# A change to a kernel

A Trainium2 kernel in Tile. Each change is traced through the code before it is run; then its result is given, and at the end why.

## The inputs

From the reference program:

~~~python
kernel_name = 'mk_sandwich_d1_jaxref_r4_2e9ffb'
_drawn_inputs = setup_inputs
def setup_inputs(seed: int=0):
    np.random.seed(seed)
    _w = jnp.asarray
    def _L0_attn_setup():
        import math
        import jax, jax.numpy as jnp
        import numpy as np
        N_HEADS = 16
        D_EMBED = 256
        key = jax.random.key(seed)
        ks = jax.random.split(key, 5)
        b, l, d = (2, 512, D_EMBED)
        return {'x': jax.random.normal(ks[0], (b, l, d), dtype=jnp.float32), 'w_in': jax.random.normal(ks[1], (3 * d, d), dtype=jnp.float32) * 0.02, 'b_in': jax.random.normal(ks[2], (3 * d,), dtype=jnp.float32) * 0.02, 'w_out': jax.random.normal(ks[3], (d, d), dtype=jnp.float32) * 0.02, 'b_out': jax.random.normal(ks[4], (d,), dtype=jnp.float32) * 0.02}
    _L0_attn_in = _L0_attn_setup()
    def _L0_ffn_setup():
        import jax, jax.numpy as jnp
        import numpy as np
        B, S, D, F, E, R = (4, 512, 256, 1024, 8, 4)
        key = jax.random.key(seed)
        ks = jax.random.split(key, 8)
        s_in = 1.0 / np.sqrt(D)
        s_ff = 1.0 / np.sqrt(F)
        return {'hidden_states': jax.random.normal(ks[0], (B, S, D), jnp.float32), 'gate_W': jax.random.normal(ks[1], (E, D), jnp.float32) * s_in, 'gate_b': jnp.zeros((E,), jnp.float32), 'wi_W': jax.random.normal(ks[2], (F, D), jnp.float32) * s_in, 'wi_b': jnp.zeros((F,), jnp.float32), 'wo_W': jax.random.normal(ks[3], (D, F), jnp.float32) * s_ff, 'wo_b': jnp.zeros((D,), jnp.float32), 'lora_A': jax.random.normal(ks[4], (E, R, D), jnp.float32) * s_in, 'lora_B': jax.random.normal(ks[5], (E, F, R), jnp.float32) * 0.02}
    _L0_ffn_in = _L0_ffn_setup()
    _d = {'L0_attn_x': _L0_attn_in['x'], 'L0_attn_w_in': _L0_attn_in['w_in'], 'L0_attn_b_in': _L0_attn_in['b_in'], 'L0_attn_w_out': _L0_attn_in['w_out'], 'L0_attn_b_out': _L0_attn_in['b_out'], 'L0_ffn_gate_W': _L0_ffn_in['gate_W'], 'L0_ffn_gate_b': _L0_ffn_in['gate_b'], 'L0_ffn_wi_W': _L0_ffn_in['wi_W'], 'L0_ffn_wi_b': _L0_ffn_in['wi_b'], 'L0_ffn_wo_W': _L0_ffn_in['wo_W'], 'L0_ffn_wo_b': _L0_ffn_in['wo_b'], 'L0_ffn_lora_A': _L0_ffn_in['lora_A'], 'L0_ffn_lora_B': _L0_ffn_in['lora_B']}
    _x0 = _d['L0_attn_x']
    _d['L0_attn_x'] = jax.random.normal(jax.random.fold_in(jax.random.key(seed), 1), (8, 512, 256), dtype=_x0.dtype)
    del _x0
    return _d
def setup_inputs(seed=0):
    import zlib
    import numpy as np
    out = dict(_drawn_inputs(seed))
    spreads = {'L0_ffn_gate_b': (0.0, 0.1), 'L0_ffn_wi_b': (0.0, 0.1), 'L0_ffn_wo_b': (0.0, 0.1)}
    factors = {}
    for name, (base, spread) in spreads.items():
        noise = np.random.default_rng([zlib.crc32(name.encode()), seed]).standard_normal(out[name].shape)
        drawn = base * np.exp(spread * noise) if base else spread * noise
        out[name] = jnp.asarray(drawn.astype(out[name].dtype))
    for name, factor in factors.items():
        out[name] = (out[name] * factor).astype(out[name].dtype)
    return out
~~~

## The kernel

This version passes the check below.

~~~python
from contextlib import ExitStack
import numpy as np
import concourse.bass as bass
import concourse.tile as tile
from concourse import mybir
from concourse._compat import with_exitstack
from concourse.masks import make_identity
F32 = mybir.dt.float32
F32R = mybir.dt.float32r
AF = mybir.ActivationFunctionType
ALU = mybir.AluOpType
AX = mybir.AxisListType
P = 128
H = 16
HD = 16
NE = 8
R = 4
EPS = 1e-5
SCALE = 0.25
@with_exitstack
def kernel_body(
    ctx: ExitStack,
    tc: tile.TileContext,
    x: bass.AP,
    wqk: bass.AP,
    bqk: bass.AP,
    wv: bass.AP,
    bv: bass.AP,
    wout: bass.AP,
    bout: bass.AP,
    wga: bass.AP,
    gb: bass.AP,
    wi: bass.AP,
    lb: bass.AP,
    low: bass.AP,
    wo: bass.AP,
    wob: bass.AP,
    out: bass.AP,
):
    nc = tc.nc
    B, L, D = x.shape
    NC = L // P
    ND = D // P
    F = wi.shape[2]
    NF = F // P
    NG = 2
    NP = 4
    GA = NE + NE * R
    KL = lb.shape[0]
    ER = NE * R
    const = ctx.enter_context(tc.tile_pool(name="const", bufs=1))
    io = ctx.enter_context(tc.tile_pool(name="io", bufs=3))
    work = ctx.enter_context(tc.tile_pool(name="work", bufs=2))
    unit = ctx.enter_context(tc.tile_pool(name="unit", bufs=2))
    small = ctx.enter_context(tc.tile_pool(name="small", bufs=2))
    ps_s = ctx.enter_context(tc.tile_pool(name="ps_s", bufs=3, space=bass.MemoryType.PSUM))
    ps_w = ctx.enter_context(tc.tile_pool(name="ps_w", bufs=2, space=bass.MemoryType.PSUM))
    def f32(t):
        return t.bitcast(F32)
    xts = {}
    def load_x(b):
        xts[b] = io.tile([P, NC, D], F32, tag="xt", name=f"xt_{b}")
        nc.sync.dma_start(out=xts[b], in_=x[b].rearrange("(p c) d -> p c d", c=NC))
    def split(hi, lo, src, eng):
        if eng is nc.gpsimd:
            eng.tensor_scalar(hi, src, 1.0, 0.0, ALU.mult, ALU.add)
        else:
            eng.tensor_copy(hi, src)
        eng.tensor_tensor(lo, src, f32(hi), ALU.subtract)
    def flat(t):
        n = len(t.shape) - 1
        if n == 1:
            return t
        names = "abcdef"[:n]
        return t.rearrange(f"p {' '.join(names)} -> p ({' '.join(names)})")
    def weight(name, src, eng, scale=None):
        hi = const.tile(list(src.shape), F32R, tag=f"{name}h", name=f"{name}h")
        lo = const.tile(list(src.shape), F32R, tag=f"{name}l", name=f"{name}l")
        fs, fh, fl = flat(src), flat(hi), flat(lo)
        n = fs.shape[1]
        for i in range(0, n, 1024):
            m = min(1024, n - i)
            t = work.tile([P, 1024], F32, tag="xn", name=f"{name}_{i}")
            nc.sync.dma_start(out=t[:, :m], in_=fs[:, i : i + m])
            split(fh[:, i : i + m], fl[:, i : i + m], t[:, :m], eng)
        return hi, lo
    def on_all_partitions(name, src):
        t = const.tile([P, src.shape[0]], F32, tag=name, name=name)
        nc.sync.dma_start(out=t, in_=src.partition_broadcast(P))
        return t
    load_x(0)
    wqk_h = const.tile([P, ND, 2, NG, P], F32R, tag="wqkh", name="wqkh")
    wqk_l = const.tile([P, ND, 2, NG, P], F32R, tag="wqkl", name="wqkl")
    wqk_f = work.tile([P, ND, 2, NG, P], F32, tag="xn", name="wqk_f")
    for dc in range(ND):
        nc.sync.dma_start(out=wqk_f[:, dc], in_=wqk[:, dc])
    bqk_sb = const.tile([P, 2, NG], F32, tag="bqk", name="bqk")
    nc.sync.dma_start(out=bqk_sb, in_=bqk)
    for dc in range(ND):
        q_f, k_f = flat(wqk_f[:, dc, 0]), flat(wqk_f[:, dc, 1])
        nc.vector.tensor_scalar(q_f, q_f, SCALE, None, ALU.mult)
        split(flat(wqk_h[:, dc]), flat(wqk_l[:, dc]), flat(wqk_f[:, dc]), nc.vector)
    nc.vector.tensor_scalar(bqk_sb[:, 0], bqk_sb[:, 0], SCALE, None, ALU.mult)
    ident = const.tile([P, P], F32, tag="ident", name="ident")
    make_identity(nc, ident)
    mhalf = const.tile([P, NC], F32, tag="mhalf", name="mhalf")
    nc.gpsimd.memset(mhalf, -0.5)
    rank = const.tile([P, NE], F32, tag="rank", name="rank")
    for e in range(NE):
        nc.gpsimd.memset(rank[:, e : e + 1], float(NE - e))
    wv_h, wv_l = weight("wv", wv, nc.gpsimd)
    bv_sb = on_all_partitions("bv", bv)
    load_x(1)
    late = {}
    def late_weights():
        late["wout"] = weight("wout", wout, nc.gpsimd)
        late["bout"] = on_all_partitions("bout", bout)
        yield
        t = work.tile([P, ND, GA], F32, tag="xn", name="wga_f")
        nc.sync.dma_start(out=t, in_=wga)
        wga_hl = const.tile([P, ND, 2, GA], F32R, tag="wga", name="wga")
        nc.vector.tensor_copy(wga_hl[:, :, 0], t)
        nc.vector.tensor_tensor(wga_hl[:, :, 1], t, f32(wga_hl[:, :, 0]), ALU.subtract)
        late["wga"] = wga_hl
        late["gb"] = on_all_partitions("gb", gb)
        yield
        t = work.tile([P, F], F32, tag="xn", name="lb_f")
        nc.sync.dma_start(out=t[:KL], in_=lb)
        low_sb = const.tile([P, 1], F32, tag="low", name="low")
        nc.sync.dma_start(out=low_sb[:KL], in_=low)
        lbs = const.tile([P, F], F32R, tag="lbs", name="lbs")
        hi = work.tile([P, F], F32R, tag="xn", name="lb_h")
        nc.vector.tensor_copy(hi[:KL], t[:KL])
        nc.vector.scalar_tensor_tensor(
            lbs[:KL], f32(hi[:KL]), low_sb[:KL], t[:KL], ALU.mult, ALU.add
        )
        late["lbs"] = lbs
        yield
        late["wi"] = weight("wi", wi, nc.gpsimd)
        yield
        late["wo"] = weight("wo", wo, nc.gpsimd)
        late["wob"] = on_all_partitions("wob", wob)
        yield
    axs_sb = []
    for i in range(2):
        t = const.tile([P, 2 * P], F32R, tag=f"axs{i}", name=f"axs{i}")
        nc.vector.memset(f32(t[3 * ER : 4 * ER]), 1.0)
        axs_sb.append(t)
    def split_ps(hi, lo, ps, how, bias=None, relu=False):
        func = AF.Relu if relu else AF.Identity
        kw = {} if bias is None else {"bias": bias}
        if how == "A":
            nc.scalar.activation(hi, ps, func, **kw)
            if relu:
                nc.vector.scalar_tensor_tensor(lo, ps, 0.0, f32(hi), ALU.max, ALU.subtract)
            elif bias is None:
                nc.vector.tensor_tensor(lo, ps, f32(hi), ALU.subtract)
            else:
                nc.vector.scalar_tensor_tensor(lo, ps, bias, f32(hi), ALU.add, ALU.subtract)
        else:
            full = work.tile(list(ps.shape), F32, tag="full", name="full", bufs=3)
            nc.scalar.activation(full, ps, func, **kw)
            nc.gpsimd.tensor_scalar(hi, full, 1.0, 0.0, ALU.mult, ALU.add)
            nc.gpsimd.tensor_tensor(lo, full, f32(hi), ALU.subtract)
    def layernorm(src, n, pool, tag, name):
        st = small.tile([P, NC, nc.vector.BN_STATS_DIM], F32, tag="st", name=f"st_{name}")
        mv = small.tile([P, NC, nc.vector.BN_AGGR_DIM], F32, tag="mv", name=f"mv_{name}")
        for c in range(n):
            nc.vector.bn_stats(st[:, c, :], src[:, c, :])
            nc.vector.bn_aggr(mv[:, c, :], st[:, c, :])
        yield
        nr = small.tile([P, 2, NC], F32, tag="nr", name=f"nr_{name}")
        nc.gpsimd.tensor_scalar(nr[:, 1, :n], mv[:, :n, 1], 1.0, EPS, ALU.mult, ALU.add)
        nc.gpsimd.tensor_tensor(nr[:, 1, :n], nr[:, 1, :n], mhalf[:, :n], ALU.pow)
        nc.gpsimd.tensor_scalar(nr[:, 0, :n], mv[:, :n, 0], -1.0, 0.0, ALU.mult, ALU.add)
        dst = pool.tile([P, n, D], F32, tag=tag, name=f"ln_{name}")
        for c in range(n):
            nc.gpsimd.tensor_scalar(
                dst[:, c, :], src[:, c, :], nr[:, 0, c : c + 1], nr[:, 1, c : c + 1],
                ALU.add, ALU.mult,
            )
        yield
        return dst
    def transposed(src, name):
        ps = ps_w.tile([P, ND, 2 * P], F32, tag="ps", name=f"pst_{name}")
        for dc in range(ND):
            for c in range(2):
                nc.tensor.transpose(
                    ps[:, dc, c * P : (c + 1) * P], src[:, c, dc * P : (dc + 1) * P], ident
                )
        return ps
    def three(ps, wh, wl, xh, xl, start=True, stop=True):
        terms = [
            (w, xx)
            for k in range(len(wh))
            for w, xx in ((wh[k], xh[k]), (wh[k], xl[k]), (wl[k], xh[k]))
        ]
        for i, (w, xx) in enumerate(terms):
            nc.tensor.matmul(
                ps, w, xx, start=start and i == 0, stop=stop and i == len(terms) - 1
            )
    state = [{} for _ in range(B)]
    def project(b):
        st = state[b]
        xn = yield from layernorm(xts[b], NC, work, "xn", f"x_{b}")
        xh = work.tile([P, ND, L], F32R, tag="xnh", name=f"xnh_{b}", bufs=1)
        xl = work.tile([P, ND, L], F32R, tag="xnl", name=f"xnl_{b}", bufs=1)
        for h in range(2):
            ps = transposed(xn[:, 2 * h : 2 * h + 2], f"xn_{b}_{h}")
            toks = slice(h * 2 * P, (h + 1) * 2 * P)
            split_ps(xh[:, :, toks], xl[:, :, toks], ps, HOW["xn"])
            yield
        xhs = [xh[:, dc, :] for dc in range(ND)]
        xls = [xl[:, dc, :] for dc in range(ND)]
        for g in range(NG):
            for t in range(2):
                ps = ps_w.tile([P, L], F32, tag="ps", name=f"psqk_{b}_{g}_{t}")
                three(
                    ps,
                    [wqk_h[:, dc, t, g, :] for dc in range(ND)],
                    [wqk_l[:, dc, t, g, :] for dc in range(ND)],
                    xhs, xls,
                )
                hl = work.tile([P, 2, L], F32R, tag="hl", name=f"hl_{b}_{g}_{t}")
                split_ps(
                    hl[:, 0, :], hl[:, 1, :], ps, HOW["qk"], bias=bqk_sb[:, t, g : g + 1]
                )
                rows = work.tile([P, NP, L], F32R, tag="rows", name=f"rows_{b}_{g}_{t}", bufs=4)
                for i in range(2 * NP):
                    head = f32(hl[HD * i : HD * (i + 1)])
                    for u in range(2):
                        src = (head[:, u : u + 1, :].to_broadcast([HD, 2, L]), head)[t]
                        r0 = 64 * (i % 2) + 32 * u
                        nc.sync.dma_start(
                            out=f32(rows[r0 : r0 + 32, i // 2, :]), in_=src
                        )
                st["qk"[t], g] = rows
                yield
        v = work.tile([P, NC, D], F32, tag="v", name=f"v_{b}")
        for c2 in range(NC // 2):
            ps = ps_w.tile([P, 2, D], F32, tag="ps", name=f"psv_{b}_{c2}")
            for i in range(2):
                cols = slice((2 * c2 + i) * P, (2 * c2 + i + 1) * P)
                three(
                    ps[:, i, :],
                    [a[:, cols] for a in xhs], [a[:, cols] for a in xls],
                    [wv_h[:, dc, :] for dc in range(ND)], [wv_l[:, dc, :] for dc in range(ND)],
                )
                yield
            nc.vector.tensor_tensor(
                v[:, 2 * c2 : 2 * c2 + 2, :], ps,
                bv_sb.unsqueeze(1).to_broadcast([P, 2, D]), ALU.add,
            )
        st["v"] = v
    def scores(b, order):
        st = state[b]
        if "esum" not in st:
            st["esum"] = work.tile([P, NC, H], F32, tag="esum", name=f"esum_{b}")
        esum = st["esum"]
        for g, c in order:
            q, k = st["q", g], st["k", g]
            for j in range(NP):
                sc = ps_s.tile([P, 2, L], F32, tag="sc", name=f"sc_{b}_{g}_{c}_{j}")
                for e in range(2):
                    r0 = 64 * e
                    nc.tensor.matmul(
                        sc[:, e, :],
                        q[r0 : r0 + 64, j, c * P : (c + 1) * P],
                        k[r0 : r0 + 64, j, :],
                        start=True, stop=True,
                    )
                nmax = small.tile([P, 2], F32, tag="nmax", name=f"nmax_{b}_{g}_{c}_{j}", bufs=6)
                nc.vector.tensor_reduce(nmax, sc, AX.X, ALU.max, negate=True)
                for e in range(2):
                    h = 8 * g + 2 * j + e
                    nc.scalar.activation(
                        sc[:, e, :], sc[:, e, :], AF.Exp, bias=nmax[:, e : e + 1],
                        accum_out=esum[:, c, h : h + 1],
                    )
                yield
    def attend_and_feed(b, half):
        st = state[b]
        name = f"{b}_{half}"
        cs = slice(2 * half, 2 * half + 2)
        esum, v = st["esum"][:, cs, :], st["v"][:, cs, :]
        asum = small.tile([P, 2, H], F32, tag="asum", name=f"asum_{name}")
        nc.vector.reciprocal(asum, esum)
        nc.vector.tensor_mul(asum, esum, asum)
        o = unit.tile([P, 2, D], F32, tag="o", name=f"o_{name}")
        nc.gpsimd.tensor_tensor(
            o.rearrange("p c (h d) -> p (c h) d", d=HD),
            v.rearrange("p c (h d) -> p (c h) d", d=HD),
            asum.rearrange("p c h -> p (c h)").unsqueeze(2).to_broadcast([P, 2 * H, HD]),
            ALU.mult,
        )
        yield
        ps = transposed(o, f"o_{name}")
        oh = unit.tile([P, ND, 2 * P], F32R, tag="oh", name=f"oh_{name}")
        ol = unit.tile([P, ND, 2 * P], F32R, tag="ol", name=f"ol_{name}")
        split_ps(flat(oh), flat(ol), flat(ps), HOW["o"])
        yield
        wout_h, wout_l = late["wout"]
        y = unit.tile([P, 2, D], F32, tag="y", name=f"y_{name}")
        ps = ps_w.tile([P, 2, D], F32, tag="ps", name=f"psy_{name}")
        for i in range(2):
            cols = slice(i * P, (i + 1) * P)
            three(
                ps[:, i, :],
                [oh[:, dc, cols] for dc in range(ND)],
                [ol[:, dc, cols] for dc in range(ND)],
                [wout_h[:, dc, :] for dc in range(ND)],
                [wout_l[:, dc, :] for dc in range(ND)],
            )
            yield
        nc.vector.tensor_tensor(
            y, ps, late["bout"].unsqueeze(1).to_broadcast([P, 2, D]), ALU.add
        )
        x1 = yield from layernorm(y, 2, unit, "x1", f"y_{name}")
        nc.gpsimd.tensor_tensor(x1, xts[b][:, cs], x1, ALU.add)
        yield
        x2 = yield from layernorm(x1, 2, unit, "x2", f"x1_{name}")
        ps = transposed(x2, f"x2_{name}")
        xh = unit.tile([P, ND, 2 * P], F32R, tag="x2h", name=f"x2h_{name}")
        xl = unit.tile([P, ND, 2 * P], F32R, tag="x2l", name=f"x2l_{name}")
        split_ps(flat(xh), flat(xl), flat(ps), HOW["x2"])
        yield
        wga_hl = late["wga"]
        psg = ps_w.tile([P, 2, 2, GA], F32, tag="ps", name=f"psg_{name}")
        for c in range(2):
            cols = slice(c * P, (c + 1) * P)
            for dc in range(ND):
                nc.tensor.matmul(
                    psg[:, c], xh[:, dc, cols], wga_hl[:, dc], start=(dc == 0), stop=False
                )
                nc.tensor.matmul(
                    psg[:, c, 0], xl[:, dc, cols], wga_hl[:, dc, 0],
                    start=False, stop=(dc == ND - 1),
                )
        yield
        ga = small.tile([P, 2, GA], F32, tag="ga", name=f"ga_{name}")
        nc.vector.tensor_reduce(ga, psg.rearrange("p c t m -> p c m t"), AX.X, ALU.add)
        lg = small.tile([P, 2, NE], F32, tag="lg", name=f"lg_{name}")
        nc.vector.tensor_add(
            lg, ga[:, :, :NE], late["gb"].unsqueeze(1).to_broadcast([P, 2, NE])
        )
        best = small.tile([P, 2], F32, tag="best", name=f"best_{name}")
        nc.vector.tensor_reduce(best, lg, AX.X, ALU.max)
        nc.vector.tensor_tensor(
            lg, lg, best.unsqueeze(2).to_broadcast([P, 2, NE]), ALU.is_equal
        )
        nc.vector.tensor_mul(lg, lg, rank.unsqueeze(1).to_broadcast([P, 2, NE]))
        first = small.tile([P, 2], F32, tag="first", name=f"first_{name}")
        nc.vector.tensor_reduce(first, lg, AX.X, ALU.max)
        nc.vector.tensor_tensor(
            lg, lg, first.unsqueeze(2).to_broadcast([P, 2, NE]), ALU.is_equal
        )
        ax = small.tile([P, 2, ER], F32, tag="ax", name=f"ax_{name}")
        nc.vector.tensor_tensor(
            ax.rearrange("p c (e r) -> p c e r", r=R),
            ga[:, :, NE:].rearrange("p c (e r) -> p c e r", r=R),
            lg.unsqueeze(3).to_broadcast([P, 2, NE, R]),
            ALU.mult,
        )
        ax3 = small.tile([P, 2, 3, ER], F32R, tag="ax3", name=f"ax3_{name}")
        nc.vector.tensor_copy(ax3[:, :, 0], ax)
        nc.vector.tensor_copy(ax3[:, :, 1], ax)
        nc.vector.tensor_tensor(ax3[:, :, 2], ax, f32(ax3[:, :, 0]), ALU.subtract)
        yield
        psa = ps_w.tile([P, 2 * P], F32, tag="ps", name=f"psa_{name}")
        for c in range(2):
            nc.tensor.transpose(
                psa[: 3 * ER, c * P : (c + 1) * P],
                f32(ax3[:, c]).rearrange("p t m -> p (t m)"), ident,
            )
        axs = axs_sb[half]
        nc.scalar.activation(axs[: 3 * ER], psa[: 3 * ER], AF.Copy)
        yield
        (wi_h, wi_l), (wo_h, wo_l), lbs = late["wi"], late["wo"], late["lbs"]
        hh, hl = [], []
        for f2 in range(NF // 2):
            ps = ps_w.tile([P, 2, 2 * P], F32, tag="ps", name=f"psh_{name}_{f2}")
            for i in range(2):
                fs = slice((2 * f2 + i) * P, (2 * f2 + i + 1) * P)
                three(
                    ps[:, i, :],
                    [wi_h[:, dc, fs] for dc in range(ND)],
                    [wi_l[:, dc, fs] for dc in range(ND)],
                    [xh[:, dc, :] for dc in range(ND)],
                    [xl[:, dc, :] for dc in range(ND)],
                    stop=False,
                )
                nc.tensor.matmul(ps[:, i, :], lbs[:KL, fs], axs[:KL], start=False, stop=True)
                yield
            a = work.tile([P, 2, 2 * P], F32R, tag="hTh", name=f"hTh_{name}_{f2}", bufs=5)
            c = work.tile([P, 2, 2 * P], F32R, tag="hTl", name=f"hTl_{name}_{f2}", bufs=5)
            split_ps(flat(a), flat(c), flat(ps), HOW["h"][f2], relu=True)
            for i in range(2):
                hh.append(a[:, i])
                hl.append(c[:, i])
        yield
        z = unit.tile([P, 2, D], F32, tag="z", name=f"z_{name}")
        ps = ps_w.tile([P, 2, D], F32, tag="ps", name=f"psz_{name}")
        for i in range(2):
            cols = slice(i * P, (i + 1) * P)
            for f0 in range(0, NF, 2):
                three(
                    ps[:, i, :],
                    [hh[f][:, cols] for f in range(f0, f0 + 2)],
                    [hl[f][:, cols] for f in range(f0, f0 + 2)],
                    [wo_h[:, f, :] for f in range(f0, f0 + 2)],
                    [wo_l[:, f, :] for f in range(f0, f0 + 2)],
                    start=(f0 == 0), stop=(f0 == NF - 2),
                )
                yield
        nc.vector.tensor_tensor(
            z, ps, late["wob"].unsqueeze(1).to_broadcast([P, 2, D]), ALU.add
        )
        res = yield from layernorm(z, 2, unit, "res", f"z_{name}")
        nc.gpsimd.tensor_tensor(res, x1, res, ALU.add)
        nc.sync.dma_start(
            out=out[b].rearrange("(p c) d -> p c d", c=NC)[:, cs], in_=res
        )
        yield
    per = NG * NC * NP
    streams = []
    def stream(steps, n, t0, t1):
        streams.append([steps, n, t0, t1, 0])
    def advance(t):
        for s in streams:
            steps, n, t0, t1, done = s
            while s[4] < n * min(1.0, (t - t0) / (t1 - t0)):
                s[4] += 1
                next(steps, None)
    units = []
    def unit_after(b, half):
        steps = attend_and_feed(b, half)
        units.append(steps)
        if len(units) > 2:
            for _ in units[-3]:
                pass
        yield from steps
    for _ in project(0):
        pass
    stream(late_weights(), 6, *[w for w in WIN["late"]])
    for b in range(B):
        t = per * b
        if b + 1 < B:
            stream(project(b + 1), 15, t + WIN["project"][0], t + WIN["project"][1])
        last = b == B - 1
        for half in range(2):
            w0, w1 = WIN["last" if last else "attend"][half]
            stream(unit_after(b, half), 34, t + w0, t + w1)
    for b in range(B):
        if b + 2 < B:
            load_x(b + 2)
        if b < B - 1:
            order = [(g, c) for g in range(NG) for c in range(NC)]
        else:
            order = [(g, c) for h in range(2) for g in range(NG) for c in range(2 * h, 2 * h + 2)]
        for i, _ in enumerate(scores(b, order)):
            advance(per * b + i + 1)
    for i in range(2 * per):
        advance(per * B + i)
    for s in streams:
        for _ in s[0]:
            pass
WIN = {
    "late": (0, 20),
    "project": (1, 28),
    "attend": ((32, 56), (40, 64)),
    "last": ((16, 33), (32, 52)),
}
HOW = {"xn": "A", "qk": "B", "o": "B", "x2": "A", "h": "BBBB"}
def _k_major(w):
    n, k = w.shape
    return w.T.reshape(k // P, P, n).transpose(1, 0, 2)
def _laid_out(L0_attn_x, L0_attn_w_in, L0_attn_b_in, L0_attn_w_out, L0_attn_b_out,
              L0_ffn_gate_W, L0_ffn_gate_b, L0_ffn_wi_W, L0_ffn_wi_b, L0_ffn_wo_W, L0_ffn_wo_b,
              L0_ffn_lora_A, L0_ffn_lora_B):
    D = L0_attn_x.shape[-1]
    F = L0_ffn_wi_W.shape[0]
    w_in = L0_attn_w_in.reshape(H, 3, HD, D)
    b_in = L0_attn_b_in.reshape(H, 3, HD)
    wqk = w_in[:, :2].swapaxes(0, 1)
    bqk = b_in[:, :2].swapaxes(0, 1).reshape(2, 2, P)
    lb = L0_ffn_lora_B.transpose(0, 2, 1).reshape(-1, F)
    low = np.zeros((3 * NE * R + 2, 1), np.float32)
    low[NE * R : 2 * NE * R] = -1
    low[-1] = -1
    return {
        "x": L0_attn_x,
        "wqk": _k_major(wqk.reshape(-1, D)).reshape(P, D // P, 2, 2, P),
        "bqk": bqk.transpose(2, 0, 1),
        "wv": _k_major(w_in[:, 2].reshape(-1, D)),
        "bv": b_in[:, 2].reshape(-1),
        "wout": _k_major(L0_attn_w_out),
        "bout": L0_attn_b_out,
        "wga": _k_major(np.concatenate([L0_ffn_gate_W, L0_ffn_lora_A.reshape(-1, D)])),
        "gb": L0_ffn_gate_b,
        "wi": _k_major(L0_ffn_wi_W),
        "lb": np.concatenate([lb, lb, lb, L0_ffn_wi_b[None], L0_ffn_wi_b[None]]),
        "low": low,
        "wo": _k_major(L0_ffn_wo_W),
        "wob": L0_ffn_wo_b,
    }
def kernel(**inputs):
    import concourse.bacc as bacc
    from concourse.bass_utils import run_bass_kernel_spmd
    nc = bacc.Bacc("TRN2", target_bir_lowering=False, num_devices=1)
    arrays, args = {}, []
    for name, a in _laid_out(**{k: np.asarray(v) for k, v in inputs.items()}).items():
        a = np.ascontiguousarray(a)
        arrays[f"in_{name}"] = a
        args.append(
            nc.dram_tensor(
                f"in_{name}", a.shape, mybir.dt.from_np(a.dtype), kind="ExternalInput"
            ).ap()
        )
    args.append(
        nc.dram_tensor("out", arrays["in_x"].shape, F32, kind="ExternalOutput").ap()
    )
    with tile.TileContext(nc) as tc:
        kernel_body(tc, *args)
    return run_bass_kernel_spmd(nc, [arrays], core_ids=[0]).results[0]["out"]
~~~

## The check

Each version is built for the chip and then run in the instruction-level simulator with its race detector on. The run must end, and the outputs must be finite and agree with the reference within bounds. A version can fail by a data race, a semaphore race, a deadlock, NaN or inf, wrong values, a read of memory that it has not written, or a refusal by the build. The simulator fills memory that was never written with NaN and refuses most reads of bytes that still belong to an earlier tile. Tile gives a tile its slot at its first write; tiles of one tag take their slots in the order in which the code first writes them, while other ready work may be reordered; a deadlock over slots is found when the kernel is built.

## Change 1, to the kernel above

~~~diff
--- before.py
+++ after.py
@@ -49,7 +49,7 @@
     KL = lb.shape[0]
     ER = NE * R
     const = ctx.enter_context(tc.tile_pool(name="const", bufs=1))
-    io = ctx.enter_context(tc.tile_pool(name="io", bufs=3))
+    io = ctx.enter_context(tc.tile_pool(name="io", bufs=XB))
     work = ctx.enter_context(tc.tile_pool(name="work", bufs=2))
     unit = ctx.enter_context(tc.tile_pool(name="unit", bufs=2))
     small = ctx.enter_context(tc.tile_pool(name="small", bufs=2))
@@ -200,7 +200,7 @@
                 ps, w, xx, start=start and i == 0, stop=stop and i == len(terms) - 1
             )
     state = [{} for _ in range(B)]
-    def project(b):
+    def prepare(b):
         st = state[b]
         xn = yield from layernorm(xts[b], NC, work, "xn", f"x_{b}")
         xh = work.tile([P, ND, L], F32R, tag="xnh", name=f"xnh_{b}", bufs=1)
@@ -210,74 +210,79 @@
             toks = slice(h * 2 * P, (h + 1) * 2 * P)
             split_ps(xh[:, :, toks], xl[:, :, toks], ps, HOW["xn"])
             yield
-        xhs = [xh[:, dc, :] for dc in range(ND)]
-        xls = [xl[:, dc, :] for dc in range(ND)]
-        for g in range(NG):
-            for t in range(2):
-                ps = ps_w.tile([P, L], F32, tag="ps", name=f"psqk_{b}_{g}_{t}")
-                three(
-                    ps,
-                    [wqk_h[:, dc, t, g, :] for dc in range(ND)],
-                    [wqk_l[:, dc, t, g, :] for dc in range(ND)],
-                    xhs, xls,
-                )
-                hl = work.tile([P, 2, L], F32R, tag="hl", name=f"hl_{b}_{g}_{t}")
-                split_ps(
-                    hl[:, 0, :], hl[:, 1, :], ps, HOW["qk"], bias=bqk_sb[:, t, g : g + 1]
-                )
-                rows = work.tile([P, NP, L], F32R, tag="rows", name=f"rows_{b}_{g}_{t}", bufs=4)
-                for i in range(2 * NP):
-                    head = f32(hl[HD * i : HD * (i + 1)])
-                    for u in range(2):
-                        src = (head[:, u : u + 1, :].to_broadcast([HD, 2, L]), head)[t]
-                        r0 = 64 * (i % 2) + 32 * u
-                        nc.sync.dma_start(
-                            out=f32(rows[r0 : r0 + 32, i // 2, :]), in_=src
-                        )
-                st["qk"[t], g] = rows
-                yield
+        st["xh"] = [xh[:, dc, :] for dc in range(ND)]
+        st["xl"] = [xl[:, dc, :] for dc in range(ND)]
+    def project(b, g):
+        st = state[b]
+        for t in range(2):
+            ps = ps_w.tile([P, L], F32, tag="ps", name=f"psqk_{b}_{g}_{t}")
+            three(
+                ps,
+                [wqk_h[:, dc, t, g, :] for dc in range(ND)],
+                [wqk_l[:, dc, t, g, :] for dc in range(ND)],
+                st["xh"], st["xl"],
+            )
+            hl = work.tile([P, 2, L], F32R, tag="hl", name=f"hl_{b}_{g}_{t}", bufs=HLB)
+            split_ps(
+                hl[:, 0, :], hl[:, 1, :], ps, HOW["qk"], bias=bqk_sb[:, t, g : g + 1]
+            )
+            st["hl", g, t] = hl
+            yield
+    def lay_out(b, p):
+        st = state[b]
+        g, j = divmod(p, NP)
+        for t in range(2):
+            rows = work.tile([P, L], F32R, tag=f"rows{t}", name=f"rows_{b}_{p}_{t}", bufs=RB)
+            for e in range(2):
+                i = 2 * j + e
+                head = f32(st["hl", g, t][HD * i : HD * (i + 1)])
+                for u in range(2):
+                    src = (head[:, u : u + 1, :].to_broadcast([HD, 2, L]), head)[t]
+                    r0 = 64 * e + 32 * u
+                    nc.sync.dma_start(out=f32(rows[r0 : r0 + 32, :]), in_=src)
+            st["qk"[t], p] = rows
+    def values(b):
+        st = state[b]
         v = work.tile([P, NC, D], F32, tag="v", name=f"v_{b}")
+        st["v"] = v
         for c2 in range(NC // 2):
             ps = ps_w.tile([P, 2, D], F32, tag="ps", name=f"psv_{b}_{c2}")
             for i in range(2):
                 cols = slice((2 * c2 + i) * P, (2 * c2 + i + 1) * P)
                 three(
                     ps[:, i, :],
-                    [a[:, cols] for a in xhs], [a[:, cols] for a in xls],
+                    [a[:, cols] for a in st["xh"]], [a[:, cols] for a in st["xl"]],
                     [wv_h[:, dc, :] for dc in range(ND)], [wv_l[:, dc, :] for dc in range(ND)],
                 )
-                yield
+                if i == 0:
+                    yield
             nc.vector.tensor_tensor(
                 v[:, 2 * c2 : 2 * c2 + 2, :], ps,
                 bv_sb.unsqueeze(1).to_broadcast([P, 2, D]), ALU.add,
             )
-        st["v"] = v
+            yield
     def scores(b, order):
         st = state[b]
-        if "esum" not in st:
-            st["esum"] = work.tile([P, NC, H], F32, tag="esum", name=f"esum_{b}")
-        esum = st["esum"]
-        for g, c in order:
-            q, k = st["q", g], st["k", g]
-            for j in range(NP):
-                sc = ps_s.tile([P, 2, L], F32, tag="sc", name=f"sc_{b}_{g}_{c}_{j}")
-                for e in range(2):
-                    r0 = 64 * e
-                    nc.tensor.matmul(
-                        sc[:, e, :],
-                        q[r0 : r0 + 64, j, c * P : (c + 1) * P],
-                        k[r0 : r0 + 64, j, :],
-                        start=True, stop=True,
-                    )
-                nmax = small.tile([P, 2], F32, tag="nmax", name=f"nmax_{b}_{g}_{c}_{j}", bufs=6)
-                nc.vector.tensor_reduce(nmax, sc, AX.X, ALU.max, negate=True)
-                for e in range(2):
-                    h = 8 * g + 2 * j + e
-                    nc.scalar.activation(
-                        sc[:, e, :], sc[:, e, :], AF.Exp, bias=nmax[:, e : e + 1],
-                        accum_out=esum[:, c, h : h + 1],
-                    )
-                yield
+        esum = work.tile([P, NC, H], F32, tag="esum", name=f"esum_{b}")
+        st["esum"] = esum
+        for p, c in order:
+            q, k = st["q", p], st["k", p]
+            sc = ps_s.tile([P, 2, L], F32, tag="sc", name=f"sc_{b}_{p}_{c}")
+            for e in range(2):
+                r0 = 64 * e
+                nc.tensor.matmul(
+                    sc[:, e, :], q[r0 : r0 + 64, c * P : (c + 1) * P], k[r0 : r0 + 64, :],
+                    start=True, stop=True,
+                )
+            nmax = small.tile([P, 2], F32, tag="nmax", name=f"nmax_{b}_{p}_{c}", bufs=6)
+            nc.vector.tensor_reduce(nmax, sc, AX.X, ALU.max, negate=True)
+            for e in range(2):
+                h = 2 * p + e
+                nc.scalar.activation(
+                    sc[:, e, :], sc[:, e, :], AF.Exp, bias=nmax[:, e : e + 1],
+                    accum_out=esum[:, c, h : h + 1],
+                )
+            yield
     def attend_and_feed(b, half):
         st = state[b]
         name = f"{b}_{half}"
@@ -286,7 +291,7 @@
         asum = small.tile([P, 2, H], F32, tag="asum", name=f"asum_{name}")
         nc.vector.reciprocal(asum, esum)
         nc.vector.tensor_mul(asum, esum, asum)
-        o = unit.tile([P, 2, D], F32, tag="o", name=f"o_{name}")
+        o = unit.tile([P, 2, D], F32, tag="o", name=f"o_{name}", bufs=1)
         nc.gpsimd.tensor_tensor(
             o.rearrange("p c (h d) -> p (c h) d", d=HD),
             v.rearrange("p c (h d) -> p (c h) d", d=HD),
@@ -300,7 +305,7 @@
         split_ps(flat(oh), flat(ol), flat(ps), HOW["o"])
         yield
         wout_h, wout_l = late["wout"]
-        y = unit.tile([P, 2, D], F32, tag="y", name=f"y_{name}")
+        y = unit.tile([P, 2, D], F32, tag="y", name=f"y_{name}", bufs=1)
         ps = ps_w.tile([P, 2, D], F32, tag="ps", name=f"psy_{name}")
         for i in range(2):
             cols = slice(i * P, (i + 1) * P)
@@ -398,7 +403,7 @@
                 hh.append(a[:, i])
                 hl.append(c[:, i])
         yield
-        z = unit.tile([P, 2, D], F32, tag="z", name=f"z_{name}")
+        z = unit.tile([P, 2, D], F32, tag="z", name=f"z_{name}", bufs=1)
         ps = ps_w.tile([P, 2, D], F32, tag="ps", name=f"psz_{name}")
         for i in range(2):
             cols = slice(i * P, (i + 1) * P)
@@ -421,12 +426,13 @@
             out=out[b].rearrange("(p c) d -> p c d", c=NC)[:, cs], in_=res
         )
         yield
-    per = NG * NC * NP
+    NPR = H // 2
+    per = NPR * NC
     streams = []
     def stream(steps, n, t0, t1):
         streams.append([steps, n, t0, t1, 0])
     def advance(t):
-        for s in streams:
+        for s in sorted(streams, key=lambda s: s[2]):
             steps, n, t0, t1, done = s
             while s[4] < n * min(1.0, (t - t0) / (t1 - t0)):
                 s[4] += 1
@@ -439,25 +445,47 @@
             for _ in units[-3]:
                 pass
         yield from steps
-    for _ in project(0):
+    def laid_out(b, p):
+        lay_out(b, p)
+        yield
+    for steps in (prepare(0), project(0, 0)):
+        for _ in steps:
+            pass
+    for p in range(NP):
+        lay_out(0, p)
+    for _ in project(0, 1):
         pass
-    stream(late_weights(), 6, *[w for w in WIN["late"]])
+    for p in range(NP, NPR):
+        lay_out(0, p)
+    stream(values(0), 4, *WIN["values0"])
+    stream(late_weights(), 6, *WIN["late"])
     for b in range(B):
         t = per * b
         if b + 1 < B:
-            stream(project(b + 1), 15, t + WIN["project"][0], t + WIN["project"][1])
-        last = b == B - 1
+            w0, w1 = WIN["prepare"] if b else WIN["prepare0"]
+            stream(prepare(b + 1), 5, t + w0, t + w1)
+            for g in range(NG):
+                w0, w1 = WIN["project"][g]
+                stream(project(b + 1, g), 3, t + w0, t + w1)
+            w0, w1 = WIN["values"]
+            stream(values(b + 1), 5, t + w0, t + w1)
+            for p in range(NPR):
+                t1 = t + NC * p + WIN["rows"]
+                stream(laid_out(b + 1, p), 1, t1 - 1, t1)
+        w = WIN["last"] if b == B - 1 else WIN["before"] if b == B - 2 else WIN["attend"]
         for half in range(2):
-            w0, w1 = WIN["last" if last else "attend"][half]
-            stream(unit_after(b, half), 34, t + w0, t + w1)
+            stream(unit_after(b, half), 34, t + w[half][0], t + w[half][1])
+    load_x(2)
     for b in range(B):
-        if b + 2 < B:
-            load_x(b + 2)
         if b < B - 1:
-            order = [(g, c) for g in range(NG) for c in range(NC)]
+            order = [(p, c) for p in range(NPR) for c in range(NC)]
         else:
-            order = [(g, c) for h in range(2) for g in range(NG) for c in range(2 * h, 2 * h + 2)]
+            order = [
+                (p, c) for h in range(2) for p in range(NPR) for c in range(2 * h, 2 * h + 2)
+            ]
         for i, _ in enumerate(scores(b, order)):
+            if i == WIN["load"] and 0 < b < B - 2:
+                load_x(b + 2)
             advance(per * b + i + 1)
     for i in range(2 * per):
         advance(per * B + i)
@@ -466,11 +494,21 @@
             pass
 WIN = {
     "late": (0, 20),
-    "project": (1, 28),
-    "attend": ((32, 56), (40, 64)),
-    "last": ((16, 33), (32, 52)),
+    "values0": (-1, 1),
+    "prepare0": (1, 3),
+    "prepare": (-8, 2),
+    "project": ((3, 6), (19, 22)),
+    "values": (10, 16),
+    "rows": 7,
+    "load": 16,
+    "attend": ((32, 60), (48, 76)),
+    "before": ((32, 48), (40, 56)),
+    "last": ((16, 40), (32, 52)),
 }
 HOW = {"xn": "A", "qk": "B", "o": "B", "x2": "A", "h": "BBBB"}
+XB = 4
+HLB = 2
+RB = 8
 def _k_major(w):
     n, k = w.shape
     return w.T.reshape(k // P, P, n).transpose(1, 0, 2)
~~~

### Trace

1. The diff by hunk.
   - `io` goes to `bufs=XB` (4).
   - `project(b)` is split into `prepare(b)` (tags `xn`, `xnh`, `xnl`), `project(b, g)` (tag `hl`, `bufs=HLB` = 2), `lay_out(b, p)` (tags `rows0`, `rows1`, one [P, L] tile per head pair, 8 slots each) and `values(b)` (tag `v`).
   - `scores` walks pairs p and chunks c; `esum` is created at its start.
   - `o`, `y` and `z` drop to one slot.
   - `advance` sorts streams by start time. The windows, the startup and the `load_x` points change.

2. Space. `xt` is 4*256*4 = 4096 bytes, so `io` grows by 4096. The old `rows` took 4 × 8192 = 32768; the new ones take 2 tags × 8 × 2048 = 32768. `o`, `y` and `z` each give back 2048, so 6144 in all. The net is 2048 bytes less. PSUM is unchanged: `sc` is two banks in 3 slots, `ps` one bank in 2 slots, eight banks in total.

3. Do the head indices still agree? `g, j = divmod(p, NP)`, `i = 2 * j + e`, `r0 = 64 * e + 32 * u`. Formerly the row was `64 * (i % 2) + 32 * u` and the column `i // 2`, which are the same e and j. `h = 2 * p + e` equals `8 * g + 2 * j + e`. The two u copies fill rows 0–31 and 32–63 of each half, so all 128 partitions are written before the K=64 matmuls read them. The stationary [64, 128] and moving [64, 512] shapes are as before.

4. Startup. `prepare(0)` runs to its end and sets `st["xh"]`. `project(0, 0)` makes two `hl` tiles, `lay_out` p = 0..3 reads them, then `project(0, 1)` reuses both slots and p = 4..7 follow. `values(0)` has window (-1, 1): at `advance(1)` the fraction is 1, so four `next` calls run, and the fourth reaches the yield after the second `tensor_tensor` into `v`. All of v(0) is written.

5. `xnh` has one slot. `prepare(1)` has window (1, 3): at t=2 it takes three steps (2.5 rounded up), at t=3 the fifth, which sets `st["xh"]`. values(0) finished at t=1, before `xnh_1` is written. In general prepare(b+1) starts at 32b-8, while xh(b) is last used by project(b, 1) at 32b-10 and values(b) at 32b-16. The reads come earlier in the code.

6. Is `st["hl", g, t]` there for each `lay_out`, and does its slot survive? project(b+1, 0) steps at 32b+4, +5 and +6; pairs 0..3 are laid out at +7, +11, +15 and +19. project(b+1, 1) steps at +20, +21 and +22, after pair 3; pairs 4..7 come at +23, +27, +31 and +35. The +35 one is the next batch's +3, one ahead of project(b+2, 0) at +4. Each `hl` is read fully before its successor is traced.

7. `rows` slots. Pair p of b+1 is traced at 32b+4p+7, after 4p+7 score steps; pair p of b ended after 4p+4. First use of pair 0 of b+1 is at 32(b+1), long after +7. In the last batch pair 7 is used from step index 14 and was laid out at relative time 3. Eight slots hold eight pairs with no inversion.

8. `xt` slots. x(0) and x(1) load first and x(2) before the loop; then at i == 16 for b = 1..5 come x(3)..x(7). prepare(3) begins after 56, and x(3) loads near 48. prepare(7) begins after 184; x(7) loads near 176. x(b+2) takes x(b-2)'s slot at 32b+16; unit (b-2, 1) has ended by 32(b-2)+76 = 32b+12. The key exists and the slot's readers precede.

9. `v` has two slots: v(b+1) takes that of v(b-1). values(b+1) has window (10, 16): at 32b+12 its second step writes v(b+1). The second half of unit b-1 starts at 32(b-1)+48 = 32b+16, so its read of v(b-1) in the `o` multiply is traced at 32b+17. With b=1, v(2) is traced at 44 and the last read of v(0) at 49. Here allocation precedes the old tile's last read in code order. Does that close a cycle?

10. The vector add into v(2) waits for v(0)'s release. That release needs `reciprocal` and `tensor_mul` on `asum`, then the Pool multiply into `o_0_1`. esum(0) was complete at 32. `asum` has two slots. `o` has one, freed by the transposes of `o_0_0`, traced at t=33 into a `ps` tile that comes before `psv_2_0` in tag order. None of these needs v(2) or a `ps` tile behind `psv_2`. Both psv tiles may occupy the two `ps` banks meanwhile, but the `o` multiply writes SBUF. Since other ready work may be reordered past a write that lacks a slot, the chain can go first and v(0) is freed. This rests on that reordering: in strict code order on the Vector queue the add would sit ahead of the `reciprocal` and block.

11. The same inversion at its last occurrence: v(7) is traced at 204, v(5)'s last read at 209. `o_5_0` was transposed near 193, so the same chain is ready.

12. One-slot `y` and `z`. A unit has 34 steps; `o` lives over steps 1–2, `y` 5–6, `z` 31–32. Apart from (7,0) and (7,1), neighbouring units start 16 time units apart with length 28 (about 19 steps), or 8 apart with length 16 (17 steps). For the pair (5,1) at 208–236 and (6,0) at 224–240, `z` falls near 234 and 239. For (7,0) and (7,1), near 262 and 275. No overlap.

13. `hTh` has five slots, four per unit, read up to step 30. (5,1) reaches step 30 at 232; (6,0) creates its first at 232, and `sorted` puts the earlier start first. The others are wider apart.

14. `ps` tiles held over yields (`psy`, `psg`, `psz`, `psh`, `psv`) can make a third wait. `psz` needs only finished `hh` tiles and `z`; `psv` needs the chain of step 10. None needs a later `ps` tile.

15. `esum(b)` takes esum(b-2) at 32b, last read at 32b-15. Unit (7,0) starts at 241, when chunks 0 and 1 of all eight pairs are done.

16. Weighing. Indices, space and first writes hold. The riskiest new access is the early write of `v`, closed by the independence of `nc.vector.reciprocal(asum, esum)` and the `o` multiply from it. The forecast is a pass; a slot deadlock over `v` is the main alternative.

Verdict before the run: it passes the check (chance of passing: 75 in 100).

### Result

The version passed the check.

## Why change 1 passed

A near version deadlocked:

~~~text
DeadlockException: Deadlock detected!
Tile xt_4_2097 (needed by I-2098, InstDMACopy from kernel.py::63) is waiting for a slot of tag 'xt' of pool 'io' (bufs=4); all of that tag's slots are held by xt_0_76, xt_1_116, xt_2_285, xt_3_1184.
Tile xnh_1_314 (needed by I-321, InstActivation from kernel.py::153) is waiting for a slot of tag 'xnh' of pool 'work' (bufs=1); all of that tag's slots are held by xnh_0_141.
Tile psv_0_0_331 (needed by I-332, InstMatmult from kernel.py::199) is waiting for a slot of tag 'ps' of pool 'ps_w' (bufs=2); all of that tag's slots are held by pst_xn_1_0_316, pst_xn_1_1_323.
[cut]
~~~

From that version to this one:

~~~diff
--- before.py
+++ after.py
@@ -463,5 +463,5 @@
         t = per * b
         if b + 1 < B:
-            w0, w1 = WIN["prepare"]
+            w0, w1 = WIN["prepare"] if b else WIN["prepare0"]
             stream(prepare(b + 1), 5, t + w0, t + w1)
             for g in range(NG):
@@ -495,5 +495,6 @@
 WIN = {
     "late": (0, 20),
-    "values0": (0, 4),
+    "values0": (-1, 1),
+    "prepare0": (1, 3),
     "prepare": (-8, 2),
     "project": ((3, 6), (19, 22)),
~~~

The easiest break is the single slot of `xnh`: `xnh_1` must not be written, in code order, before `values(0)` has read `xnh_0` if the transposes that feed it, `pst_xn_1_0` and `pst_xn_1_1`, then hold both `ps` slots. `"values0": (-1, 1)` gives four steps at `advance(1)`, which is all of `values(0)`. `"prepare0": (1, 3)`, chosen by `if b else WIN["prepare0"]`, gives no step there, then three at 2 and two at 3.

In the near version `prepare(1)` used (-8, 2). At `advance(1)` that is 5 × 9/10 = 4.5, so all five steps ran. The sort by start put them ahead of the first step of `values(0)`, which started at 0. Both `pst_xn_1_0` and `pst_xn_1_1` then took the `ps` slots. Their `split_ps` writes `xnh_1`, which waits for `xnh_0`; `xnh_0` waits for `values(0)`; its `psv_0_0` waits for a `ps` slot. The message names all three tiles; its `xt_4` wait is likely a consequence.

The rule comes from the message and the code: a write that lacks its slot must not keep slots that the old tile's remaining readers need. The early `v` write breaks code order too. It can pass because the `reciprocal` and the `o` multiply that free the old `v` need no `ps` slot and may be reordered ahead of it.

On a chip. No chip run of this version is shown, and a pass in the simulator leaves that open.

The trace in hindsight. The forecast was right. Step 5 decided it: `values(0)` is traced before `xnh_1`. It did not take up the `ps` half of the cycle, and step 16 ranked `v` above it.

Step 12 is one tick late in "`z` falls near 234" for (5,1). Step 31 runs at 233 (34 × 25/28 = 30.4, so 31 steps), and the first step of unit (6,1), also at 233, drains (5,1) through `units[-3]`. So `z` is over at 233, still before (6,0) writes its own at 239. Step 5 gives window ends as last uses: the last reads of xh(b) are traced at 32b-11 in `project(b, 1)` and at 32b-18 in `values(b)`, which only widens its margin.

The result settles the doubt of steps 9 to 11: the early `v` writes did not block, as the reordering that step 10 relied on allows.

To carry over. When generators are re-timed so that a one-slot tile's next write can be traced near its old reads, run the window fractions and the sort at the first ticks. Then check whether the waiting writer's inputs hold PSUM slots that the old tile's last readers need.
